# A change to a kernel

A Trainium2 kernel in raw Bass. Each change is traced through the code before it is run; then its result is given, and at the end why.

## The inputs

From the reference program:

~~~python
kernel_name = 'mk_perceiver_d2_seqx_r4_2c8ace'
~~~

The reference program's inputs, by name, type and shape:

~~~text
x: float32 [1, 128, 256]
ctx_768: float32 [1, 12544, 192]
mask_1x1xSxS2_bk0: bool [1, 1, 128, 12544]
L0_xattn_Wq: float32 [256, 256]
L0_xattn_bq: float32 [256]
L0_xattn_Wk: float32 [192, 256]
L0_xattn_bk: float32 [256]
L0_xattn_Wv: float32 [192, 256]
L0_xattn_bv: float32 [256]
L0_xattn_Wo: float32 [256, 256]
L0_xattn_bo: float32 [256]
L0_attn_Wk: float32 [64, 256]
L0_attn_Wv: float32 [64, 256]
L0_attn_Wq: float32 [64, 256]
L0_attn_Wg: float32 [1, 256]
L0_attn_bg: float32 [1]
L0_attn_Wo: float32 [256, 64]
L0_ffn_W1: float32 [1024, 256]
L0_ffn_b1: float32 [1024]
L0_ffn_W2: float32 [256, 1024]
L0_ffn_b2: float32 [256]
L1_xattn_ln_gamma: float32 [256]
L1_xattn_ln_beta: float32 [256]
L1_xattn_Wq: float32 [256, 1024]
L1_xattn_Wkv: float32 [192, 2048]
L1_xattn_Wo: float32 [1024, 256]
L1_xattn_bo: float32 [256]
L1_attn_Wq: float32 [256, 256]
L1_attn_Wk: float32 [256, 256]
L1_attn_Wv: float32 [256, 256]
L1_attn_Wo: float32 [256, 256]
L1_attn_alibi_slopes: float32 [16]
L1_attn_power: float32 [1]
L1_ffn_packed_weight: int32 [16384]
L1_ffn_weight_scale: float32 [1]
L1_ffn_bias: float32 [256]
~~~

## The kernel

This version passes the check below. Parts that the changes do not touch are left out, as marked.

~~~python
from contextlib import ExitStack
import numpy as np
import concourse.bass as bass
from concourse import mybir
F32 = mybir.dt.float32
F32R = mybir.dt.float32r
BF16 = mybir.dt.bfloat16
I32 = mybir.dt.int32
U8 = mybir.dt.uint8
ALU = mybir.AluOpType
ACT = mybir.ActivationFunctionType
AX_X = mybir.AxisListType.X
AX_XY = mybir.AxisListType.XY
P = 128
T = 128
C = 256
CKV = 192
S2 = 12544
H = 16
HQ = H * T
D0 = C // H
# ... lines 22 to 24 left out
FF = 4 * C
CH = 896
NCH = S2 // CH
TPC = CH // P
NB = CH // 2
HALVES = 2 * TPC
GROUPS = H // 2
NSUP = NCH // 2
CLAMP = 10000.0
# ... lines 34 to 40 stand in the diff
PAIRS = [(W_AH, X_AH), (W_AL, X_AH), (W_AH, X_AL), (W_BH, X_B), (W_BL, X_B)]
KEYS_AT = [0, 1, 2, 3]
VALUES_AT = [4, 5, 6, 7, 8, 9, 10]
K_ORDER = [1 + sorted(KEYS_AT + VALUES_AT).index(u) for u in KEYS_AT]
V_ORDER = [1 + sorted(KEYS_AT + VALUES_AT).index(u) for u in VALUES_AT]
# ... lines 46 to 55 left out
def perceiver(nc, a, out):
    with ExitStack() as ctx:
        S = Signals(nc, ctx)
        def sb(name, shape, dt=F32):
            return ctx.enter_context(nc.sbuf_tensor(name, shape, dt))
        ps = ctx.enter_context(nc.psum_tensor("ps", [P, 8, 512], F32))
        raw = sb("raw", [P, 2, CH])
        ct = sb("ct", [P, 2, 3, CH], F32R)
        hi_tmp = sb("hi_tmp", [P, CH], F32R)
        khl = sb("khl", [P, 2, 2, CH], F32R)
        ks = sb("ks", [P, 2 * GROUPS * CH], F32R)
        ks_v = ks[:, :].rearrange("p (b g n) -> p b g n", b=2, g=GROUPS)
        qs = sb("qs", [P, HQ], F32R)
        nm = sb("nm", [P, HQ])
        v17 = sb("v17", [P, 2 * TPC * H * 17])
        v17_v = v17[:, :].rearrange("p (b t h d) -> p b t h d", b=2, t=TPC, h=H)
        pr = sb("pr", [P, 4, 1024])
        pr_flat = pr[:, :, :].rearrange("p s n -> p (s n)")
        wk0 = sb("wk0", [P, 4, C], F32R)
# ... lines 75 to 82 stand in the diff
        kabs = nm[:, 0:2 * CH].rearrange("p (t n) -> p t n", t=2)
        ksq = pr_flat[:, 2048:2048 + 2 * CH].rearrange("p (t n) -> p t n", t=2)
        con = sb("con", [P, K_END])
        rows = sb("rows", [P, 7, C])
        x = sb("x", [P, C])
        xn = sb("xn", [P, C])
        xnT = sb("xnT", [P, 2, T])
        wq0 = sb("wq0", [P, 3, C])
        bk0 = sb("bk0", [P, 2])
        wo0 = sb("wo0", [P, 2, C])
# ... lines 93 to 98 left out
        expo = sb("expo", [P, 3])
        cm = sb("cm", [P, H])
        mx = sb("mx", [P, H])
        mhi = sb("mhi", [P, H], F32R)
        ml = sb("ml", [P, H, 32])
        qabs = sb("qabs", [P, 2])
        kmax = sb("kmax", [P, 2])
        bound = sb("bound", [P, 2])
        bsum = sb("bsum", [P, 1])
        clipf = sb("clipf", [1, 1], I32)
        cnt = sb("cnt", [P, 8])
        cf = sb("cf", [1, 3, 8])
        sup = sb("sup", [1, 2, 8], I32)
        wsum = sb("wsum", [P, 2])
        thr = sb("thr", [P, 4])
# ... lines 114 to 116 left out
        on = sb("on", [P, C])
        onT = sb("onT", [P, 2, T])
        a0w = sb("a0w", [P, 2, 3 * M0 + 1])
        a0wo = sb("a0wo", [M0, C])
        nbg = sb("nbg", [P, 1])
        g1 = sb("g1", [P, 4])
        b1c = sb("b1c", [P, FF // P])
        slp = sb("slp", [P, H + 1])
        fsc = sb("fsc", [P, 1])
        pk = sb("pk", [P, 2, 64], I32)
        ffw1 = ffw[:, 0:2048].rearrange("p (k n) -> p k n", k=2)
# ... lines 128 to 135 stand in the diff
        junk = pr_flat[:, 2 * CH:3 * CH]
        wv1raw = v17[:, 0:2048].rearrange("p (k n) -> p k n", k=2)
        v1 = v17[:, 0:2048].rearrange("p (b n) -> p b n", b=2)
        q1 = v17[:, 2048:2048 + INNER]
        enc = wq0[:, 0, 0:2 * 64].bitcast(I32).rearrange("p (k n) -> p k n", k=2)
        wtf = wq0[:, 1:3, :]
        mk4 = wraw[:, 0, :, :].rearrange("p k n -> p (k n)")[:, 0:2 * CH // 4].bitcast(I32)
        mq4 = wraw[:, 1, :, :].rearrange("p k n -> p (k n)")[:, 0:2 * CH // 4].bitcast(I32)
        mflat4 = v17[:, 0:S2 // 4].bitcast(I32)
        mk = mk4.bitcast(U8).rearrange("p (b t q) -> p b t q", b=2, t=TPC)
        mq = mq4.bitcast(U8).rearrange("p (b n) -> p b n", b=2)
        mflat = mflat4.bitcast(U8)
        ident = con[:, K_ID:K_ID + P]
        tri = con[:, K_TRI:K_TRI + P]
        ones = con[:, K_ONE:K_ONE + P]
        dist = con[:, K_DIST:K_DIST + P]
# ... lines 152 to 159 stand in the diff
        def _(sp):
            def load(dst, src, name):
                sp.dma_start(dst, src).then_inc(S[name], 16)
            def carry_wait():
                sp.sem_inc(S["carried"], 1)
            load(x[:, :], a["x"], "ld_x")
            load(con[:, :], a["constants"], "ld_con")
            load(wq0[:, 0:2, :], a["Wq0"].rearrange("(k p) n -> p k n", k=2), "ld_wq0")
            load(wq0[0:1, 2, :], a["bq0"], "ld_wq0")
            load(wraw[:, 0, :, :], a["Wk0"].rearrange("(k p) n -> p k n", k=2), "ld_wkv0")
            load(wraw[:, 1, :, :], a["Wv0"].rearrange("(k p) n -> p k n", k=2), "ld_wkv0")
            load(bk0[:, :], a["bk0"], "ld_wkv0")
            def load_max0(c, first):
                if not first:
                    sp.wait_ge(S["m0_split"], c)
                load(raw[:, 0, :], ctx_t[0:P, bass.ds(c * CH, CH)], "m0_raw")
                load(raw[0:64, 1, :], ctx_t[P:CKV, bass.ds(c * CH, CH)], "m0_raw")
            load_max0(0, True)
            load(mflat4, a["mask_q"], "ld_mask")
# ... lines 179 to 184 left out
            load(nbg[:, :], a["bg"].partition_broadcast(P).rearrange("p o n -> p (o n)"), "ld_small")
            load(b1c[:, :], a["b1"], "ld_small")
            load(slp[:, 0:H], a["slopes"].partition_broadcast(P).rearrange("p o n -> p (o n)"), "ld_small")
            load(slp[:, H:H + 1], a["power"].partition_broadcast(P).rearrange("p o n -> p (o n)"), "ld_small")
# ... lines 189 to 199 stand in the diff
                load(raw[:, 0, :], ctx_t[0:P, bass.ds(c * CH, CH)], "e0_raw")
                load(raw[0:64, 1, :], ctx_t[P:CKV, bass.ds(c * CH, CH)], "e0_raw")
                load(raw[64:P, 1, :], ctx_t[P:CKV, bass.ds(c * CH, CH)], "e0_raw")
            def stack_keys(c, b):
                sp.wait_ge(S["e0_klo"], 4 * c + 6)
                carry_wait()
                sp.wait_ge(S["e0_score"], HALVES * (c + 1))
                for slot, part in ((0, 0), (1, 0), (2, 1)):
                    for g in range(4):
                        sp.dma_start(ks_v[32 * slot:32 * slot + 32, b, g::4, :].bitcast(F32),
                                     khl[32 * g:32 * g + 32, part, :, :].bitcast(F32)
                                     ).then_inc(S[f"e0_keys{b}"], 16)
            sp.wait_ge(S["m0_split"], NCH)
            load_sum0(0)
            with sp.Fori(0, NCH - 2, 2) as c:
# ... lines 215 to 217 left out
            load_sum0(NCH - 1)
            stack_keys(NCH - 2, 0)
            stack_keys(NCH - 1, 1)
            sp.wait_ge(S["o0_read"], 1)
# ... lines 222 to 224 left out
            sp.wait_ge(S["y"], 3)
            load(wo1, a["Wo1"].rearrange("(k p) n -> p k n", k=8), "ld_wo1")
            load(aw, a["A1"].rearrange("(w k p) n -> p w k n", w=4, k=2), "ld_aw")
            sp.wait_ge(S["skips"], 1)
            sp.wait_ge(S["m1_start"], 1)
# ... lines 230 to 233 left out
            with sp.Fori(0, NSUP) as s:
                f, n = kept(sp, s)
                with sp.If(f > 0):
                    for b in range(2):
                        sp.wait_ge(S["m1_split"], 2 * n + b + 1)
                        load(raw[:, 0, :], ctx_t[0:P, bass.ds((2 * s + b) * CH, CH)], "m1_raw")
                        load(raw[0:64, 1, :], ctx_t[P:CKV, bass.ds((2 * s + b) * CH, CH)], "m1_raw")
                        sp.wait_ge(S["m1_negm"], 2 * n + b + 1)
                        load(mq4[:, b * CH // 4:(b + 1) * CH // 4], a["mask_q"][:, bass.ds((2 * s + b) * (CH // 4), CH // 4)], f"m1_mask{b}")
            sp.wait_ge(S["m1_end"], 1)
            with sp.Fori(0, NSUP) as s:
                f, n = kept(sp, s)
                with sp.If(f > 0):
                    for b in range(2):
                        c = 2 * s + b
                        sp.wait_ge(S["e1_split"], 2 * n + b + 1)
                        load(raw[:, 0, :], ctx_t[0:P, bass.ds(c * CH, CH)], "e1_raw")
                        load(raw[0:64, 1, :], ctx_t[P:CKV, bass.ds(c * CH, CH)], "e1_raw")
                        load(raw[64:P, 1, :], ctx_t[P:CKV, bass.ds(c * CH, CH)], "e1_raw")
                        sp.wait_ge(S["e1_masked"], HALVES * (2 * n + b) + HALVES)
                        carry_wait()
                        load(mk4.rearrange("p (b t q) -> p b t q", b=2, t=TPC)[:, b, :, :], a["mask_k"][bass.ds(c * CH, CH), :]
                             .rearrange("(t p) q -> p t q", p=P), f"e1_mask{b}")
            sp.wait_ge(S["x_done"], 1)
            sp.dma_start(out, x[:, :]).then_inc(S["stored"], 16)
            sp.wait_ge(S["stored"], 16)
        @block.gpsimd
        def _(pool):
            pool.sem_inc(S["m0_kabs"], 2)
            pool.sem_inc(S["e0_lo"], 1)
            pool.sem_inc(S["m1_negm"], 2)
            pool.sem_inc(S["e1_split"], 1)
            def carry_waits():
                nc.gpsimd.tensor_tensor(pause[:, 2:3], pause[:, 1:2], pause[:, 1:2], ALU.add)
            powers = [0]
            def power(x, exponent):
# ... lines 270 to 301 stand in the diff
                nc.gpsimd.tensor_tensor(ksq, kn[:, b, :, :].bitcast(F32), kn[:, b, :, :].bitcast(F32),
# ... lines 303 to 317 stand in the diff
                pool.wait_ge(S["e0_lo"], c + 1)
                carry_waits()
                nc.gpsimd.tensor_copy(ct[:, b, X_AH, :], raw[:, 0, :]).then_inc(S["e0_ahi"], 1)
                nc.gpsimd.tensor_copy(hi_tmp[:, :], raw[:, 1, :]).then_inc(S["hi_tmp"], 1)
                nc.gpsimd.tensor_copy(ct[0:64, b, X_B, :], raw[0:64, 1, :])
                pool.wait_ge(S["e0_ahi"], c + 1)
                nc.gpsimd.tensor_tensor(ct[:, b, X_AL, :], raw[:, 0, :], ct[:, b, X_AH, :].bitcast(F32),
                                        ALU.subtract).then_inc(S["e0_alo"], 1)
                pool.wait_ge(S["hi_tmp"], c + 1)
# ... lines 327 to 333 stand in the diff
            pool.wait_ge(S["thr"], 1)
            pool.wait_ge(S["ld_ffw"], 32)
            pool.wait_ge(S["o0_read"], 1)
            for k, w in ((0, ffw[:, 0:2048]), (1, ffw[:, 2048:4096])):
                nc.gpsimd.tensor_scalar(nm[:, :], w, thr[:, 2 + k:3 + k], None, ALU.is_lt).then_inc(S["tern"], 1)
                pool.wait_ge(S["tern"], 3 * k + 1)
                nc.gpsimd.tensor_scalar(w, w, thr[:, k:k + 1], None, ALU.is_gt).then_inc(S["tern"], 1)
                pool.wait_ge(S["tern"], 3 * k + 2)
                nc.gpsimd.tensor_tensor(w, w, nm[:, :], ALU.subtract).then_inc(S["tern"], 1)
                pool.wait_ge(S["tern"], 3 * k + 3)
            power(rstd[:, :], expo[:, 0:1])
            power(rstd[:, :], expo[:, 0:1])
            power(rstd[:, :], expo[:, 0:1])
            pool.wait_ge(S["power"], 6)
# ... lines 348 to 351 left out
            def kept(eng, s):
                f = eng.value_load(sup[0:1, 0, bass.ds(s, 1)], min_val=0, max_val=1)
                n = eng.value_load(sup[0:1, 1, bass.ds(s, 1)], min_val=0, max_val=NSUP)
                return f, n
            pool.wait_ge(S["m1_start"], 1)
            with pool.Fori(0, NSUP) as s:
                f, n = kept(pool, s)
                with pool.If(f > 0):
                    for b in range(2):
# ... lines 361 to 364 left out
                        nc.gpsimd.tensor_scalar(negm[:, b, :], mq[:, b, :], 1.0, BIG, ALU.subtract,
                                                ALU.mult).then_inc(S["m1_negm"], 1)
            pool.wait_ge(S["m1_end"], 1)
            with pool.Fori(0, NSUP) as s:
                f, n = kept(pool, s)
                with pool.If(f > 0):
                    for b in range(2):
# ... lines 372 to 381 left out
                        nc.gpsimd.tensor_tensor(ct[:, b, X_AL, :], raw[:, 0, :],
                                                ct[:, b, X_AH, :].bitcast(F32), ALU.subtract
                                                ).then_inc(S["e1_hi"], 1)
                        pool.wait_ge(S["e1_hi"], 3 * g + 3)
                        nc.gpsimd.tensor_tensor(ct[64:P, b, X_B, :], raw[64:P, 1, :],
                                                hi_tmp[64:P, :].bitcast(F32), ALU.subtract
                                                ).then_inc(S["e1_split"], 1)
            power(rstd[:, :], expo[:, 0:1])
            power(rstd[:, :], expo[:, 0:1])
        @block.scalar
        def _(act):
            act.sem_inc(S["m0_keys"], 4)
# ... lines 394 to 397 left out
            def transposed(tag, src, dst):
                act.wait_ge(S["turned"], turn(tag))
                nc.scalar.copy(dst, src).then_inc(S["turned_sb"], 1)
            def xnT_copy(tag):
                transposed(tag, ps[:, 0, 0:2 * T], xnT[:, :, :].rearrange("p k t -> p (k t)"))
            act.wait_ge(S["ld_wkv0"], 48)
            for w, i in ((wk0, 0), (wv0, 1)):
                nc.scalar.copy(w[:, W_AH, :], wraw[:, i, 0, :])
# ... lines 406 to 413 stand in the diff
                nc.scalar.copy(ct[:, b, X_AH, :], raw[:, 0, :])
                nc.scalar.copy(ct[0:64, b, X_B, :], raw[0:64, 1, :]).then_inc(S["m0_split"], 1)
            def keys_max0(c, b):
                act.wait_ge(S["m0_head"], H * c + H)
                act.wait_ge(S["m0_kabs"], c + 1)
                for i in range(4):
                    t, n = i // 2, i % 2
# ... lines 421 to 447 stand in the diff
                if stacked is not None and i == 0:
                    act.wait_ge(S[stacked[0]], stacked[1])
                nc.scalar.activation(khl[:, 0, t, n * NB:(n + 1) * NB], ps[:, 5 + i % 2, 0:NB], ACT.Identity,
# ... lines 451 to 456 stand in the diff
            def chunk0(c, b, i2, keys):
                for u in range(HALVES):
                    g = HALVES * c + u
                    act.wait_ge(S["e0_ok"], g + 1)
                    act.wait_ge(S["e0_pv"], g + 11)
                    nc.scalar.activation(pr[:, (HALVES * b + u) % 4, :], bank(2 * (u % 2), 2), ACT.Exp
# ... lines 463 to 466 left out
            with act.Fori(0, (NCH - 2) // 2) as i2:
                for b in range(2):
                    chunk0(2 * i2 + b, b, i2, True)
            chunk0(NCH - 2, 0, NSUP - 1, True)
            chunk0(NCH - 1, 1, NSUP - 1, False)
            act.wait_ge(S["e0_pv"], HALVES * NCH + 14)
            nc.scalar.copy(oacc[:, :, :].rearrange("p a q -> p (a q)"), ps[:, 4, :]).then_inc(S["o0_read"], 1)
# ... lines 474 to 482 left out
            nc.scalar.copy(on[:, 0:M0], ps[:, 1, 0:M0])
# ... lines 484 to 488 left out
            nc.scalar.activation(xn[:, 0:T], xn[:, 0:T], ACT.Exp).then_inc(S["ga_decay"], 1)
            act.wait_ge(S["ga_reads"], 1)
            nc.scalar.copy(onT[0:M0, 0, :], ps[0:M0, 6, 0:T]).then_inc(S["ga_reads_sb"], 1)
# ... lines 492 to 494 left out
            nc.scalar.copy(wv1[:, W_BH, :], wv1raw[:, 1, :]).then_inc(S["wv1_hi"], 1)
            xnT_copy("x3")
            act.wait_ge(S["q1_ps"], 1)
            nc.scalar.mul(q1, bank(1, 2), D1 ** -0.5).then_inc(S["q1"], 1)
            act.wait_ge(S["qa_ps"], 1)
            nc.scalar.copy(asp[:, 0, :], bank(0, 4)).then_inc(S["qa_hi"], 1)
            act.wait_ge(S["qb_ps"], 1)
            nc.scalar.copy(asp[:, 2, :], bank(4, 4)).then_inc(S["qb_hi"], 1)
# ... lines 503 to 507 left out
            with act.Fori(0, NSUP) as s:
                f, n = kept(act, s)
                with act.If(f > 0):
                    for b in range(2):
# ... lines 512 to 515 left out
                        nc.scalar.copy(ct[0:64, b, X_B, :], raw[0:64, 1, :]).then_inc(S["m1_split"], 1)
            act.wait_ge(S["m1_row"], 1)
            nc.scalar.copy(asp[64:96, 3, :], bank(0, 4)[64:96, :]).then_inc(S["a5_max"], 1)
            with act.Fori(0, NSUP) as s:
                f, n = kept(act, s)
                with act.If(f > 0):
                    for b in range(2):
                        g = 2 * n + b
                        for u in range(HALVES):
# ... lines 525 to 530 left out
                            if u % 2 == 0:
                                act.wait_ge(S["e1_vps"], TPC * g + u // 2 + 1)
# ... lines 533 to 538 left out
            nc.scalar.copy(v17[:, 0:H * 17].rearrange("p (h d) -> p h d", h=H)[:, :, 0:D0],
                           ps[:, 2, 0:C].rearrange("p (h d) -> p h d", h=H)).then_inc(S["sa_kv"], 1)
            act.wait_ge(S["sa_half"], 1)
            nc.scalar.activation(pr_flat[:, 0:HQ], pr_flat[:, 0:HQ], ACT.Ln).then_inc(S["sa_ln"], 1)
# ... lines 543 to 548 left out
        def _(dve):
            V = nc.vector
            steps = [0]
            def link(ins):
                steps[0] += 1
                ins.then_inc(S["dve_step"], 1)
                dve.wait_ge(S["dve_step"], steps[0])
            powers = [0]
            def on_pool(what):
                powers[0] += 1
                dve.sem_inc(S["to_power"], 1)
                dve.wait_ge(S["power"], powers[0])
            dve.sem_inc(S["m0_red"], 2)
            dve.sem_inc(S["m0_merge"], 1)
            dve.sem_inc(S["e0_v"], 1)
            dve.sem_inc(S["e0_klo"], 2)
# ... lines 565 to 568 left out
            def layernorm(tag):
                link(V.bn_stats(st6[:, :], x[:, :]))
                link(V.bn_aggr(mv[:, :], st6[:, :]))
                link(V.tensor_scalar(rstd[:, :], mv[:, 1:2], EPS_LN, None, ALU.add))
                on_pool("rstd")
                steps[0] += 1
                V.tensor_scalar(xn[:, :], x[:, :], mv[:, 0:1], rstd[:, 0:1], ALU.subtract, ALU.mult
# ... lines 576 to 580 left out
            def add_to_x(src, row=None):
                if row is not None:
                    link(V.tensor_tensor(x[:, :], x[:, :], rows[:, row, :], ALU.add))
                link(V.tensor_tensor(x[:, :], x[:, :], src, ALU.add))
# ... lines 585 to 587 left out
            V.memset(mx[:, :], -3.0e38).then_inc(S["mx0"], 1)
# ... lines 589 to 591 left out
            for w, i in ((wk0, 0), (wv0, 1)):
                V.tensor_tensor(w[:, W_AL, :], wraw[:, i, 0, :], w[:, W_AH, :].bitcast(F32), ALU.subtract)
                last = V.tensor_tensor(w[:, W_BL, :], wraw[:, i, 1, :], w[:, W_BH, :].bitcast(F32),
                                       ALU.subtract)
            last.then_inc(S["w0_lo"], 1)
            dve.wait_ge(S["ld_con"], 16)
# ... lines 598 to 624 stand in the diff
                link(V.tensor_copy(mhi[:, :], mx[:, :]))
                dve.wait_ge(S["ml0"], 1)
                link(V.tensor_copy(ml[:, :, 0], mhi[:, :].bitcast(F32)))
                link(V.tensor_tensor(ml[:, :, 1], mx[:, :], mhi[:, :].bitcast(F32), ALU.subtract))
                dve.sem_inc(S[lo_name], 1)
            link(V.tensor_scalar(mx[:, :], mx[:, :], CLAMP, -CLAMP, ALU.min, ALU.max))
            minus_max("m0_ml")
            dve.wait_ge(S["m0_kabs"], NCH + 2)
            for t in range(2):
                V.tensor_reduce(kmax[:, t:t + 1], kabs[:, t, :], AX_X, ALU.max).then_inc(S["kmaxs"], 1)
            dve.wait_ge(S["kmaxs"], 2)
# ... lines 636 to 670 stand in the diff
                for u in range(HALVES):
                    k = HALVES * c + u
                    z = u % 2
                    s = bank(2 * z, 2)
                    with dve.If(clip > 0):
                        dve.wait_ge(S["e0_score"], k + 29)
                        V.scalar_tensor_tensor(s, nm[:, 1024 * z:1024 * z + 1024], CLAMP, s, ALU.add, ALU.min
                                               ).then_inc(S["clip_min"], 1)
                        dve.wait_ge(S["clip_min"], k + 1)
                        V.scalar_tensor_tensor(s, nm[:, 1024 * z:1024 * z + 1024], -CLAMP, s, ALU.add, ALU.max
# ... lines 681 to 686 left out
                    if nxt:
                        if u - 1 in KEYS_AT:
                            key_block_lo(c + 1, KEYS_AT.index(u - 1))
# ... lines 690 to 692 left out
            with dve.Fori(0, NCH - 2, 2) as c:
                for b in range(2):
                    chunk0(c + b, b, True)
            chunk0(NCH - 2, 0, True)
# ... lines 697 to 781 left out
            with dve.Fori(0, NSUP) as s:
                f, n = kept(dve, s)
                with dve.If(f > 0):
                    for b in range(2):
# ... lines 786 to 788 left out
                        for h in range(H):
# ... lines 790 to 792 left out
                            nc.vector.tensor_tensor_reduce(
# ... lines 794 to 797 left out
                                accum_out=cm[:, h:h + 1]).then_inc(S["m1_red"], 1)
                        dve.wait_ge(S["m1_red"], H * g + H + 32)
                        V.tensor_tensor(mx[:, :], mx[:, :], cm[:, :], ALU.max).then_inc(S["m1_merge"], 1)
# ... lines 801 to 804 left out
            def mask_and_sum(k, b, u):
# ... lines 806 to 812 left out
                V.tensor_tensor(acc, acc, pr[:, (HALVES * b + u) % 4, :], ALU.add).then_inc(S["e1_sum"], 1)
# ... lines 814 to 888 left out
            link(V.tensor_scalar(xn[:, :], xn[:, :], rstd[:, 0:1], None, ALU.mult))
            dve.sem_inc(S["to_turn"], 1)
            dve.wait_ge(S["y"], 6)
            add_to_x(ps[:, 3, 0:C], R_FB)
            dve.sem_inc(S["x_done"], 1)
        @block.tensor
        def _(pe):
            mm = nc.tensor.matmul
            pe.sem_inc(S["m0_proj"], 8)
            pe.sem_inc(S["m0_head"], 32)
            pe.sem_inc(S["e0_proj"], 22)
# ... lines 900 to 910 left out
            def from_xT(dst, xT, w, name):
                for k in range(2):
                    last = mm(dst, xT[:, k, :], w[:, k, :], start=(k == 0), stop=(k == 1))
                last.then_inc(S[name], 1)
# ... lines 915 to 927 stand in the diff
                    mm(dst, wq0[:, k, t * P:(t + 1) * P], xnT[:, k, :], start=(k == 0), stop=False)
                last = mm(dst, wq0[0:1, 2, t * P:(t + 1) * P], ones[0:1, :], start=False, stop=True)
            last.then_inc(S["qs_ps"], 1)
            def project_max0(c, b, blocks=range(4)):
                if 0 in blocks:
                    pe.wait_ge(S["m0_split"], c + 1)
                for i in blocks:
                    t, n = i // 2, i % 2
                    pe.wait_ge(S["m0_keys"], 4 * c + i + 1)
                    dst = ps[:, 4 + i, 0:NB]
                    mm(dst, wk0[:, W_AH, t * P:(t + 1) * P], ct[:, b, X_AH, n * NB:(n + 1) * NB],
                       start=True, stop=False)
                    mm(dst, wk0[0:64, W_BH, t * P:(t + 1) * P], ct[0:64, b, X_B, n * NB:(n + 1) * NB],
                       start=False, stop=True).then_inc(S["m0_proj"], 1)
            def heads_max0(c, b, heads):
                for h in heads:
                    t = h // 8
                    if h % 8 == 0:
                        pe.wait_ge(S["m0_keys"], 4 * c + 2 * t + 6)
                    pe.wait_ge(S["m0_red"], H * c + h + 1)
                    for n in range(2):
                        last = mm(ps[:, 2 * (h % 2) + n, 0:NB], qn[:, h, :],
                                  kn[:, b, t, n * NB:(n + 1) * NB], start=True, stop=True)
# ... lines 951 to 957 stand in the diff
                    heads_max0(c, b, range(3 * i, 3 * i + 3))
                    project_max0(c + 1, 1 - b, [i])
                heads_max0(c, b, range(12, H))
            with pe.Fori(0, NCH - 2, 2) as c:
# ... lines 962 to 968 stand in the diff
                    pe.wait_ge(S["e0_lo"], c + 2)
                pe.wait_ge(S["e0_klo"], 4 * c + i + 1)
                dst = ps[:, 5 + i % 2, 0:NB]
                for j, (w, xx) in enumerate(PAIRS):
                    last = mm(dst, wk0[:, w, t * P:(t + 1) * P], ct[:, b, xx, n * NB:(n + 1) * NB],
                              start=(j == 0), stop=(j == 4))
                last.then_inc(S["e0_proj"], 1)
            def values0(c, b, t):
                pe.wait_ge(S["e0_v"], TPC * c + t + 1)
                for j, (w, xx) in enumerate(PAIRS):
                    last = mm(ps[:, 7, 0:C], ct[:, b, xx, t * P:(t + 1) * P], wv0[:, w, :],
                              start=(j == 0), stop=(j == 4))
                last.then_inc(S["e0_proj"], 1)
            def scores0(c, b, u):
                z, t = u % 2, u // 2
                pe.wait_ge(S["e0_exp"], HALVES * c + u + 1)
                for k in range(4):
                    gg = 4 * z + k
                    last = mm(ps[:, 2 * z + k // 2, (k % 2) * 256:(k % 2) * 256 + 256],
                              ks_v[:, b, gg, t * P:(t + 1) * P], qs[:, gg * 256:gg * 256 + 256],
                              start=True, stop=True)
                last.then_inc(S["e0_score"], 1)
            def weigh0(c, b, u):
                z, t = u % 2, u // 2
                pe.wait_ge(S["e0_exp"], HALVES * c + u + 3)
                pe.wait_ge(S["e0_v"], TPC * c + t + 2)
                for k in range(8):
                    h = 8 * z + k
                    j = h % 4
                    last = mm(ps[32 * j:32 * j + 17, 4, (h // 4) * T:(h // 4 + 1) * T],
                              v17_v[:, b, t, h, :], pr[:, (HALVES * b + u) % 4, k * T:(k + 1) * T],
# ... lines 1000 to 1027 stand in the diff
            scores0(0, 0, 0)
            def step0(c, b, u, nxt, last):
                if u + 1 < HALVES:
                    scores0(c, b, u + 1)
                elif not last:
                    scores0(c + 1, 1 - b, 0)
                if nxt and u in KEYS_AT:
                    project0(c + 1, 1 - b, KEYS_AT.index(u))
                if nxt and u in VALUES_AT:
                    values0(c + 1, 1 - b, VALUES_AT.index(u))
# ... lines 1038 to 1047 left out
            with pe.Fori(0, (NCH - 2) // 2) as i2:
                for b in range(2):
                    round0(2 * i2 + b, b, i2, True)
            round0(NCH - 2, 0, NSUP - 1, False)
            for u in range(1, HALVES):
                step0(NCH - 1, 1, u, False, True)
            weigh0(NCH - 1, 1, HALVES - 1)
            pe.wait_ge(S["mask_sum"], NSUP)
            pe.wait_ge(S["e0_klo"], 4 * NCH + 2)
            mm(ps[:, 5, 0:NSUP], ones, cnt[:, 0:NSUP], start=True, stop=True).then_inc(S["cnt_ps"], 1)
# ... lines 1058 to 1082 left out
            mm(ps[0:M0, 6, 0:T], on[:, 0:M0], xn[:, 0:T], start=True, stop=True).then_inc(S["ga_reads"], 1)
            pe.wait_ge(S["ga_reads_sb"], 1)
            mm(ps[:, 7, 0:C], onT[0:M0, 0, :], a0wo[:, :], start=True, stop=True).then_inc(S["y"], 1)
# ... lines 1086 to 1126 left out
            with pe.Fori(0, NSUP) as s:
                f, n = kept(pe, s)
                with pe.If(f > 0):
                    for b in range(2):
                        g = 2 * n + b
                        pe.wait_ge(S["m1_split"], g + 2)
                        for h in range(H):
                            pe.wait_ge(S["m1_red"], H * g + h + 31)
                            for j in range(2):
                                dst = ps[:, 2 * (h % 2) + j, 0:NB]
# ... lines 1137 to 1160 left out
            def values1(g, b, t):
                pe.wait_ge(S["e1_v"], TPC * g + t + 1)
# ... lines 1163 to 1167 left out
            def weigh1(g, b, u):
                z, t = u % 2, u // 2
                pe.wait_ge(S["e1_masked"], HALVES * g + u + 29)
                pe.wait_ge(S["e1_v"], TPC * g + t + 2)
# ... lines 1172 to 1240 left out
def kernel(**inputs):
# ... lines 1242 to 1252 left out
    where = np.arange(P)
    feed = {
        "x": at("x")[0],
        "ctxT": at("ctx_768")[0].T,
        "mask_q": np.ascontiguousarray(mask).view(np.int32),
        "mask_k": np.ascontiguousarray(mask.T).view(np.int32),
        "Wq0": at("L0_xattn_Wq"), "bq0": row(at("L0_xattn_bq")),
        "Wk0": padded(at("L0_xattn_Wk")), "Wv0": padded(at("L0_xattn_Wv")),
        "bk0": at("L0_xattn_bk").reshape(2, P).T,
# ... lines 1262 to 1265 left out
        "A0": np.concatenate([at("L0_attn_Wk").T, at("L0_attn_Wg").T, at("L0_attn_Wv").T,
                              at("L0_attn_Wq").T], axis=1),
        "A0o": at("L0_attn_Wo").T, "bg": row(at("L0_attn_bg")),
        "b1": at("L0_ffn_b1").reshape(FF // P, P).T,
        "W1T": at("L0_ffn_W1").T, "W2T": at("L0_ffn_W2").T,
        "slopes": row(at("L1_attn_alibi_slopes")), "power": row(at("L1_attn_power")),
        "fscale": row(at("L1_ffn_weight_scale")),
        "packed": at("L1_ffn_packed_weight").reshape(64, C).T,
        "Wq1": at("L1_xattn_Wq"),
        "Wkt1": np.concatenate([wk1t, wk1t[:, P:CKV]], axis=1),
        "Wv1": padded(wkv1[:, INNER:]),
        "Wo1": at("L1_xattn_Wo"),
        "A1": np.concatenate([at("L1_attn_Wq").T, at("L1_attn_Wk").T, at("L1_attn_Wv").T,
                              at("L1_attn_Wo").T], axis=0),
# ... lines 1280 to 1286 stand in the diff
    a = {k: nc.dram_tensor("in_" + k, v.shape, mybir.dt.from_np(v.dtype), kind="ExternalInput").ap()
         for k, v in feed.items()}
    out = nc.dram_tensor("out", (1, T, C), F32, kind="ExternalOutput").ap()
    perceiver(nc, a, out[0])
    r = run_bass_kernel_spmd(nc, [{"in_" + k: v for k, v in feed.items()}], core_ids=[0])
    return r.results[0]["out"]
~~~

## The check

Each version is built for the chip and then run in the instruction-level simulator with its race detector on. The run must end, and the outputs must be finite and agree with the reference within bounds. A version can fail by a data race, a semaphore race, a deadlock, NaN or inf, wrong values, a read of memory that it has not written, or a refusal by the build. The simulator fills memory that was never written with NaN and refuses most reads of bytes that still belong to an earlier tile.

## Change 1, to the kernel above

~~~diff
--- before.py
+++ after.py
@@ -34,7 +34,8 @@
 EPS_LN = 1e-5
 BIG = 1.0e30
 K_ID, K_TRI, K_ONE, K_DIST, K_SEL, K_HEAD = 0, 128, 256, 384, 512, 640
-K_END = 648
+K_PAR = 648
+K_END = 650
 R_BV0, R_BO0, R_B2, R_GAM, R_BET, R_BO1, R_FB = range(7)
 W_AH, W_AL, W_BH, W_BL = range(4)
 X_AH, X_AL, X_B = range(3)
@@ -75,8 +76,11 @@
         wv0 = sb("wv0", [P, 4, C], F32R)
         ffw = sb("ffw", [P, 4096])
         wraw = sb("wraw", [P, 2, 2, C])
-        qn = ks[:, 0:HQ].rearrange("p (h q) -> p h q", h=H)
-        kn = ks[:, HQ:HQ + 4 * CH].rearrange("p (b t n) -> p b t n", b=2, t=2)
+        k0_at = 2 * GROUPS * CH - HQ - 4 * CH
+        qn = ks[:, k0_at:k0_at + HQ].rearrange("p (h q) -> p h q", h=H)
+        kn = ks[:, k0_at + HQ:].rearrange("p (b t n) -> p b t n", b=2, t=2)
+        qp = ks[:, k0_at - 8 * T:k0_at].rearrange("p (l t e q) -> p l t e q", l=2, t=2, e=2)
+        qp_raw = pr_flat[:, 0:4 * T].rearrange("p (t e q) -> p t e q", t=2, e=2)
         asp = ks[:, 0:4 * HQ].rearrange("p (w n) -> p w n", w=4)
         wv1 = ks[:, 4 * HQ:4 * HQ + 4 * INNER].rearrange("p (w n) -> p w n", w=4)
         x5 = khl[:, 0, :, :]
@@ -128,8 +132,6 @@
         ffw2 = ffw[:, 2048:4096].rearrange("p (k n) -> p k n", k=8)
         wo1 = ffw[:, 0:2048].rearrange("p (k n) -> p k n", k=8)
         aw = ffw[:, 2048:4096].rearrange("p (w k n) -> p w k n", w=4, k=2)
-        wqp = pr_flat.rearrange("p (k n) -> p k n", k=2)
-        wqp_b = ffw[0:1, 0:HQ]
         wq1 = pr_flat[:, 0:2048].rearrange("p (k n) -> p k n", k=2)
         wkt = pr_flat[:, 2048:4096].rearrange("p (k n) -> p k n", k=8)
         negm = pr_flat[:, 0:2 * CH].rearrange("p (b n) -> p b n", b=2)
@@ -152,8 +154,6 @@
         headsel = con[:, K_HEAD:K_HEAD + 8]
         def bank(b, n=1):
             return ps[:, b:b + n, :].rearrange("p b n -> p (b n)")
-        def lo_rows(k):
-            return k.rearrange("p (g e s f d) -> p g e s f d", g=GROUPS, e=2, s=4, f=2)
         ctx_t = a["ctxT"]
         block = ctx.enter_context(nc.Block())
         @block.sync
@@ -189,11 +189,19 @@
             load(fsc[:, :], a["fscale"].partition_broadcast(P).rearrange("p o n -> p (o n)"), "ld_small")
             load(pk[:, :, :], a["packed"].rearrange("(k p) n -> p k n", k=2), "ld_small")
             load_max0(1, False)
-            sp.wait_ge(S["qs_hi"], 1)
+            sp.wait_ge(S["qp"], 1)
+            qs_v = qs[:, :].rearrange("p (t g n) -> p t g n", t=2, g=4)
+            for slot, part in ((0, 0), (1, 1), (2, 0)):
+                for g in range(4):
+                    sp.dma_start(qs_v[32 * slot:32 * slot + 32, :, g, :].bitcast(F32),
+                                 qp[32 * g:32 * g + 32, part].rearrange("p t e q -> p t (e q)").bitcast(F32)
+                                 ).then_inc(S["qs_rows"], 16)
+            load_max0(2, False)
+            load_max0(3, False)
             sp.wait_ge(S["mask_sum"], NSUP)
             load(ffw1, a["W1T"].rearrange("(k p) n -> p k n", k=2), "ld_ffw")
             load(ffw2, a["W2T"].rearrange("(k p) n -> p k n", k=8), "ld_ffw")
-            with sp.Fori(2, NCH) as c:
+            with sp.Fori(4, NCH) as c:
                 load_max0(c, False)
             def load_sum0(c):
                 sp.wait_ge(S["e0_lo"], c + 1)
@@ -270,32 +278,17 @@
                 powers[0] += 1
                 pool.wait_ge(S["to_power"], powers[0])
                 nc.gpsimd.tensor_tensor(x, x, exponent, ALU.pow).then_inc(S["power"], 1)
-            nc.gpsimd.memset(wqp, 0.0).then_inc(S["wqp_zero"], 1)
-            nc.gpsimd.memset(wqp_b, 0.0).then_inc(S["wqp_zero"], 1)
-            nc.gpsimd.memset(kabs, 0.0).then_inc(S["kabs_zero"], 1)
-            pool.wait_ge(S["wqp_zero"], 2)
-            pool.wait_ge(S["kabs_zero"], 1)
-            nc.gpsimd.memset(ks[96:P, HQ + 4 * CH:].bitcast(F32), 1.0).then_inc(S["ks_ones"], 1)
-            pool.wait_ge(S["ks_ones"], 1)
             nc.gpsimd.memset(expo[:, 0:1], -0.5).then_inc(S["expo"], 1)
             nc.gpsimd.memset(expo[:, 1:3], 0.5).then_inc(S["expo"], 1)
             nc.gpsimd.memset(pause[:, 1:2], 0.0).then_inc(S["expo"], 1)
+            nc.gpsimd.memset(kabs, 0.0).then_inc(S["kabs_zero"], 1)
             pool.wait_ge(S["expo"], 3)
             power(rstd[:, :], expo[:, 0:1])
-            pool.wait_ge(S["wqp_zero"], 2)
-            pool.wait_ge(S["ld_wq0"], 32)
-            for e in range(2):
-                for slot in range(3):
-                    for k in range(2):
-                        nc.gpsimd.tensor_copy(
-                            lo_rows(wqp[:, k, :])[:, :, e, slot, e, :],
-                            wq0[:, k, :].rearrange("p (g e d) -> p g e d", g=GROUPS, e=2)[:, :, e, :])
-                    last = nc.gpsimd.tensor_copy(
-                        lo_rows(wqp_b)[:, :, e, slot, e, :],
-                        wq0[0:1, 2, :].rearrange("p (g e d) -> p g e d", g=GROUPS, e=2)[:, :, e, :])
-            last.then_inc(S["wqp"], 1)
             pool.wait_ge(S["kabs_zero"], 1)
-            pool.wait_ge(S["qs_ps"], 1)
+            pool.wait_ge(S["power"], 1)
+            nc.gpsimd.memset(ks[96:P, 0:k0_at - 8 * T].bitcast(F32), 1.0).then_inc(S["ks_ones"], 1)
+            pool.wait_ge(S["ks_ones"], 1)
+            pool.wait_ge(S["kabs_zero"], 1)
             def key_maxima(c, b):
                 pool.wait_ge(S["m0_keys"], 4 * c + 8)
                 pool.wait_ge(S["m0_kabs"], c + 2)
@@ -303,15 +296,6 @@
                                         ALU.mult).then_inc(S["m0_ksq"], 1)
                 pool.wait_ge(S["m0_ksq"], c + 1)
                 nc.gpsimd.tensor_tensor(kabs, kabs, ksq, ALU.add).then_inc(S["m0_kabs"], 1)
-            with pool.Fori(0, NCH, 2) as c:
-                for b in range(2):
-                    key_maxima(c + b, b)
-            power(kmax[:, :], expo[:, 1:3])
-            pool.wait_ge(S["m0_red"], H * NCH + 2)
-            pool.wait_ge(S["m0_kabs"], NCH + 2)
-            pool.wait_ge(S["power"], 2)
-            nc.gpsimd.memset(ks[96:P, 0:HQ + 4 * CH].bitcast(F32), 1.0).then_inc(S["ks_ones"], 1)
-            pool.wait_ge(S["ks_ones"], 2)
             def split0(c, b):
                 pool.wait_ge(S["e0_raw"], 48 * (c + 1))
                 pool.wait_ge(S["e0_proj"], 11 * c + 11)
@@ -327,7 +311,24 @@
                 pool.wait_ge(S["e0_alo"], c + 1)
                 nc.gpsimd.tensor_tensor(ct[64:P, b, X_B, :], raw[64:P, 1, :], hi_tmp[64:P, :].bitcast(F32),
                                         ALU.subtract).then_inc(S["e0_lo"], 1)
-            with pool.Fori(0, NCH, 2) as c:
+            with pool.Fori(0, NCH - 2, 2) as c:
+                for b in range(2):
+                    key_maxima(c + b, b)
+            key_maxima(NCH - 2, 0)
+            pool.wait_ge(S["m0_kabs"], NCH + 1)
+            pool.wait_ge(S["m0_proj"], 4 * (NCH - 1) + 8)
+            split0(0, 0)
+            pool.wait_ge(S["e0_lo"], 2)
+            key_maxima(NCH - 1, 1)
+            power(kmax[:, :], expo[:, 1:3])
+            pool.wait_ge(S["m0_proj"], 4 * NCH + 8)
+            split0(1, 1)
+            pool.wait_ge(S["m0_red"], H * NCH + 2)
+            pool.wait_ge(S["m0_kabs"], NCH + 2)
+            pool.wait_ge(S["e0_lo"], 3)
+            nc.gpsimd.memset(ks[96:P, k0_at - 8 * T:].bitcast(F32), 1.0).then_inc(S["ks_ones"], 1)
+            pool.wait_ge(S["ks_ones"], 2)
+            with pool.Fori(2, NCH, 2) as c:
                 for b in range(2):
                     split0(c + b, b)
             power(rstd[:, :], expo[:, 0:1])
@@ -406,8 +407,6 @@
                 last = nc.scalar.copy(w[:, W_BH, :], wraw[:, i, 1, :])
             last.then_inc(S["w0_hi"], 1)
             xnT_copy("x0")
-            act.wait_ge(S["qs_ps"], 1)
-            nc.scalar.mul(qs[0:96, :], bank(0, 4)[0:96, :], D0 ** -0.5).then_inc(S["qs_hi"], 1)
             def split_max0(c, b):
                 act.wait_ge(S["m0_raw"], 32 * (c + 1))
                 act.wait_ge(S["m0_proj"], 4 * c + 4)
@@ -421,27 +420,31 @@
                     act.wait_ge(S["m0_proj"], 4 * c + i + 9)
                     nc.scalar.activation(kn[:, b, t, n * NB:(n + 1) * NB], ps[:, 4 + i, 0:NB], ACT.Identity,
                                          bias=bk0[:, t:t + 1]).then_inc(S["m0_keys"], 1)
+            def mask_sums(pairs):
+                act.wait_ge(S["ld_mask"], 16)
+                for s in pairs:
+                    nc.scalar.activation(ffw[:, 2048:2048 + 2 * CH], mflat[:, 2 * CH * s:2 * CH * (s + 1)],
+                                         ACT.Copy, accum_out=cnt[:, s:s + 1]).then_inc(S["mask_sum"], 1)
+                    act.wait_ge(S["mask_sum"], s + 1)
             split_max0(0, 0)
             keys_max0(0, 0)
-            act.wait_ge(S["ld_mask"], 16)
-            act.wait_ge(S["qs_ps"], 1)
-            for s in range(NSUP):
-                nc.scalar.activation(ffw[:, 2048:2048 + 2 * CH], mflat[:, 2 * CH * s:2 * CH * (s + 1)],
-                                     ACT.Copy, accum_out=cnt[:, s:s + 1]).then_inc(S["mask_sum"], 1)
-                act.wait_ge(S["mask_sum"], s + 1)
             split_max0(1, 1)
+            mask_sums(range(0, 4))
             keys_max0(1, 1)
+            split_max0(2, 0)
+            mask_sums(range(4, NSUP))
+            keys_max0(2, 0)
+            split_max0(3, 1)
             act.wait_ge(S["ld_ffw"], 32)
             for k in range(2):
                 nc.scalar.activation(pr_flat[:, 0:2048], ffw[:, 2048 * k:2048 * k + 2048], ACT.Abs,
                                      accum_out=wsum[:, k:k + 1]).then_inc(S["wsum"], 1)
                 act.wait_ge(S["wsum"], k + 1)
-            with act.Fori(2, NCH, 2) as c:
+            keys_max0(3, 1)
+            with act.Fori(4, NCH, 2) as c:
                 for b in range(2):
                     split_max0(c + b, b)
                     keys_max0(c + b, b)
-            act.wait_ge(S["m0_row"], 1)
-            nc.scalar.copy(qs[96:P, :], bank(0, 4)[96:P, :]).then_inc(S["qs_max"], 1)
             def key_block_hi(c, i, proj, stacked):
                 t, n = i // 2, i % 2
                 act.wait_ge(S["e0_proj"], proj)
@@ -451,6 +454,8 @@
                                      bias=bk0[:, t:t + 1]).then_inc(S["e0_khi"], 1)
             for i in range(4):
                 key_block_hi(0, i, 22 + i + 1, None)
+            act.wait_ge(S["m0_row"], 1)
+            nc.scalar.copy(qs[96:P, :], bank(0, 4)[96:P, :]).then_inc(S["qs_max"], 1)
             act.wait_ge(S["nm_row"], 1)
             act.wait_ge(S["kmax"], 1)
             nc.scalar.copy(nm[:, :], bank(0, 4)).then_inc(S["nm"], 1)
@@ -598,27 +603,53 @@
             V.tensor_copy(selr[:, :], con[:, K_SEL:K_SEL + P]).then_inc(S["selr"], 1)
             dve.wait_ge(S["qs_ps"], 1)
             for t in range(2):
-                link(V.tensor_scalar(xn[:, t * T:(t + 1) * T], ps[:, 4, t * T:(t + 1) * T], D0 ** -0.5, None,
-                                     ALU.mult))
-                link(V.tensor_reduce(qabs[:, t:t + 1], xn[:, t * T:(t + 1) * T], AX_X, ALU.max,
-                                     apply_absolute_value=True))
-                last = V.tensor_tensor(qn[:, 8 * t:8 * t + 8, :],
-                                       xn[:, t * T:(t + 1) * T].unsqueeze(1).to_broadcast([P, 8, T]),
+                qt = xn[:, t * T:(t + 1) * T]
+                link(V.tensor_scalar(qt, ps[:, 4, t * T:(t + 1) * T], D0 ** -0.5, None, ALU.mult))
+                last = V.tensor_tensor(qn[:, 8 * t:8 * t + 8, :], qt.unsqueeze(1).to_broadcast([P, 8, T]),
                                        con[:, K_HEAD:K_HEAD + 8].unsqueeze(2).to_broadcast([P, 8, T]),
                                        ALU.mult)
             last.then_inc(S["qn"], 1)
-            dve.wait_ge(S["qs_hi"], 1)
-            V.scalar_tensor_tensor(qs[32:64, :], bank(0, 4)[32:64, :], D0 ** -0.5, qs[32:64, :].bitcast(F32),
-                                   ALU.mult, ALU.subtract).then_inc(S["qs_lo"], 1)
+            for t in range(2):
+                qt = xn[:, t * T:(t + 1) * T]
+                link(V.tensor_reduce(qabs[:, t:t + 1], qt, AX_X, ALU.max, apply_absolute_value=True))
+                link(V.tensor_tensor(qp_raw[:, t], qt.unsqueeze(1).to_broadcast([P, 2, T]),
+                                     con[:, K_PAR:K_PAR + 2].unsqueeze(2).to_broadcast([P, 2, T]), ALU.mult))
+            link(V.tensor_copy(qp[:, 0], qp_raw))
+            link(V.tensor_tensor(qp[:, 1], qp_raw, qp[:, 0].bitcast(F32), ALU.subtract))
+            dve.sem_inc(S["qp"], 1)
             dve.wait_ge(S["mx0"], 1)
-            with dve.Fori(0, NCH) as c:
+            def reduce_head(c, h):
+                dve.wait_ge(S["m0_head"], H * c + h + 33)
+                V.tensor_reduce(cm[:, h:h + 1], ps[:, 2 * (h % 2):2 * (h % 2) + 2, 0:NB], AX_XY,
+                                ALU.max).then_inc(S["m0_red"], 1)
+            def merge_max0(c):
+                dve.wait_ge(S["m0_red"], H * c + H + 2)
+                V.tensor_tensor(mx[:, :], mx[:, :], cm[:, :], ALU.max).then_inc(S["m0_merge"], 1)
+            with dve.Fori(0, NCH - 1) as c:
                 dve.wait_ge(S["m0_merge"], c + 1)
                 for h in range(H):
-                    dve.wait_ge(S["m0_head"], H * c + h + 33)
-                    V.tensor_reduce(cm[:, h:h + 1], ps[:, 2 * (h % 2):2 * (h % 2) + 2, 0:NB], AX_XY,
-                                    ALU.max).then_inc(S["m0_red"], 1)
-                dve.wait_ge(S["m0_red"], H * c + H + 2)
-                V.tensor_tensor(mx[:, :], mx[:, :], cm[:, :], ALU.max).then_inc(S["m0_merge"], 1)
+                    reduce_head(c, h)
+                merge_max0(c)
+            def key_block_lo(c, i):
+                t, n = i // 2, i % 2
+                dve.wait_ge(S["e0_khi"], 4 * c + i + 1)
+                V.scalar_tensor_tensor(khl[:, 1, t, n * NB:(n + 1) * NB], ps[:, 5 + i % 2, 0:NB],
+                                       bk0[:, t:t + 1], khl[:, 0, t, n * NB:(n + 1) * NB].bitcast(F32),
+                                       ALU.add, ALU.subtract).then_inc(S["e0_klo"], 1)
+            dve.wait_ge(S["mask_sum"], NSUP)
+            V.memset(v17_v[:, :, :, :, D0], 1.0).then_inc(S["v_ones"], 1)
+            dve.wait_ge(S["v_ones"], 1)
+            dve.wait_ge(S["m0_merge"], NCH)
+            for h in range(H):
+                reduce_head(NCH - 1, h)
+                if h in (2, 4, 6, 8):
+                    key_block_lo(0, h // 2 - 1)
+                if h >= H - TPC:
+                    t = h - (H - TPC)
+                    dve.wait_ge(S["e0_proj"], 22 + 4 + t + 1)
+                    V.tensor_copy(v17_v[:, 0, t, :, 0:D0], ps[:, 7, 0:C].rearrange("p (h d) -> p h d", h=H)
+                                  ).then_inc(S["e0_v"], 1)
+            merge_max0(NCH - 1)
             dve.wait_ge(S["m0_merge"], NCH + 1)
             def minus_max(lo_name):
                 link(V.tensor_scalar(mx[:, :], mx[:, :], -1.0, None, ALU.mult))
@@ -636,35 +667,19 @@
             on_pool("kmax")
             link(V.tensor_tensor(bound[:, :], kmax[:, :], qabs[:, :], ALU.mult))
             dve.sem_inc(S["kmax"], 1)
-            dve.wait_ge(S["bound_ps"], 1)
-            link(V.tensor_reduce(bsum[:, :], ps[:, 5, 0:2], AX_X, ALU.max))
+            dve.wait_ge(S["sums_ps"], 1)
+            link(V.tensor_reduce(bsum[:, :], ps[:, 4, 0:2], AX_X, ALU.max))
             link(V.tensor_scalar(bsum[:, :], bsum[:, :], 0.99 * CLAMP, None, ALU.is_lt))
             link(V.tensor_scalar(clipf[:, :], bsum[0:1, :], -1.0, 1.0, ALU.mult, ALU.add))
-            dve.wait_ge(S["wsum_ps"], 1)
-            link(V.tensor_scalar(thr[:, 0:2], ps[:, 6, 0:2], 1.0 / (FF * C), EPS_LN, ALU.mult, ALU.add))
+            link(V.tensor_scalar(thr[:, 0:2], ps[:, 4, 2:4], 1.0 / (FF * C), EPS_LN, ALU.mult, ALU.add))
             link(V.tensor_scalar(thr[:, 2:4], thr[:, 0:2], -0.5, None, ALU.mult))
             link(V.tensor_scalar(thr[:, 0:2], thr[:, 0:2], 0.5, None, ALU.mult))
             dve.sem_inc(S["thr"], 1)
-            dve.wait_ge(S["mask_sum"], NSUP)
-            V.memset(v17_v[:, :, :, :, D0], 1.0).then_inc(S["v_ones"], 1)
             clip = dve.value_load(clipf[0:1, 0:1], min_val=0, max_val=1)
-            def key_block_lo(c, i):
-                t, n = i // 2, i % 2
-                dve.wait_ge(S["e0_khi"], 4 * c + i + 1)
-                V.scalar_tensor_tensor(khl[:, 1, t, n * NB:(n + 1) * NB], ps[:, 5 + i % 2, 0:NB],
-                                       bk0[:, t:t + 1], khl[:, 0, t, n * NB:(n + 1) * NB].bitcast(F32),
-                                       ALU.add, ALU.subtract).then_inc(S["e0_klo"], 1)
             def value_tile(c, b, t, proj):
                 dve.wait_ge(S["e0_proj"], proj)
                 dve.wait_ge(S["e0_pv"], HALVES * c)
                 V.tensor_copy(v17_v[:, b, t, :, 0:D0], ps[:, 7, 0:C].rearrange("p (h d) -> p h d", h=H)
-                              ).then_inc(S["e0_v"], 1)
-            dve.wait_ge(S["v_ones"], 1)
-            for i in range(4):
-                key_block_lo(0, i)
-            for t in range(TPC):
-                dve.wait_ge(S["e0_proj"], 22 + 4 + t + 1)
-                V.tensor_copy(v17_v[:, 0, t, :, 0:D0], ps[:, 7, 0:C].rearrange("p (h d) -> p h d", h=H)
                               ).then_inc(S["e0_v"], 1)
             dve.wait_ge(S["nm"], 1)
             def chunk0(c, b, nxt):
@@ -915,13 +930,7 @@
             pe.wait_ge(S["ld_con"], 16)
             transposes("x0", xn)
             pe.wait_ge(S["turned_sb"], turn("x0"))
-            pe.wait_ge(S["wqp"], 1)
             pe.wait_ge(S["ld_wq0"], 32)
-            for h in range(H):
-                dst = ps[:, h // 4, (h % 4) * T:(h % 4 + 1) * T]
-                for k in range(2):
-                    mm(dst, wqp[:, k, h * P:(h + 1) * P], xnT[:, k, :], start=(k == 0), stop=False)
-                mm(dst, wqp_b[:, h * P:(h + 1) * P], ones[0:1, :], start=False, stop=True)
             for t in range(2):
                 dst = ps[:, 4, t * T:(t + 1) * T]
                 for k in range(2):
@@ -951,7 +960,6 @@
                     last.then_inc(S["m0_head"], 1)
             pe.wait_ge(S["w0_hi"], 1)
             pe.wait_ge(S["qn"], 1)
-            pe.wait_ge(S["qs_lo"], 1)
             project_max0(0, 0)
             def chunk_max0(c, b):
                 for i in range(4):
@@ -962,7 +970,6 @@
                 for b in range(2):
                     chunk_max0(c + b, b)
             chunk_max0(NCH - 2, 0)
-            heads_max0(NCH - 1, 1, range(H))
             def project0(c, b, i):
                 t, n = i // 2, i % 2
                 if i == 0:
@@ -1000,28 +1007,32 @@
                               start=False, stop=True, skip_group_check=True)
                 last.then_inc(S["e0_pv"], 1)
             pe.wait_ge(S["w0_lo"], 1)
+            for h in range(H):
+                heads_max0(NCH - 1, 1, [h])
+                if h == 1:
+                    pe.wait_ge(S["m0_keys"], 4 * NCH + 4)
+                if h in (1, 3, 5, 7):
+                    project0(0, 0, h // 2)
+                if h >= 8 and h - 8 < TPC:
+                    values0(0, 0, h - 8)
             pe.wait_ge(S["m0_ml"], 1)
             for h in range(H):
                 last = mm(ps[96:P, h // 4, (h % 4) * T:(h % 4 + 1) * T], ml[:, h, :], ident,
                           start=True, stop=True)
             last.then_inc(S["m0_row"], 1)
-            pe.wait_ge(S["m0_keys"], 4 * NCH + 4)
             pe.wait_ge(S["kmax"], 1)
-            mm(ps[:, 5, 0:2], ones, bound[:, :], start=True, stop=True).then_inc(S["bound_ps"], 1)
+            mm(ps[:, 4, 0:2], ones, bound[:, :], start=True, stop=True)
             pe.wait_ge(S["wsum"], 2)
-            mm(ps[:, 6, 0:2], ones, wsum[:, :], start=True, stop=True).then_inc(S["wsum_ps"], 1)
+            mm(ps[:, 4, 2:4], ones, wsum[:, :], start=True, stop=True).then_inc(S["sums_ps"], 1)
             pe.wait_ge(S["selr"], 1)
             pe.wait_ge(S["qs_max"], 1)
+            pe.wait_ge(S["qs_rows"], 192)
             for k in range(4):
                 last = mm(ps[:, k, :], selr[:, :], qs[:, 512 * k:512 * k + 512], start=True, stop=True)
             last.then_inc(S["nm_row"], 1)
             pe.wait_ge(S["zero"], 1)
+            pe.wait_ge(S["thr"], 1)
             mm(ps[:, 4, :], zero[:, 0:P], zero[:, :], start=True, stop=True)
-            pe.wait_ge(S["thr"], 1)
-            for i in range(4):
-                project0(0, 0, i)
-            for t in range(TPC):
-                values0(0, 0, t)
             pe.wait_ge(S["nm"], 1)
             pe.wait_ge(S["ks_ones"], 2)
             pe.wait_ge(S["e0_keys0"], 192)
@@ -1280,7 +1291,8 @@
         "constants": np.concatenate([
             where[:, None] == where[None, :], where[:, None] <= where[None, :], np.ones((P, P)),
             np.abs(where[:, None] - where[None, :]), np.repeat(where[:, None] >= 96, P, axis=1),
-            where[:, None] // D0 == np.arange(8)[None, :]], axis=1).astype(np.float32),
+            where[:, None] // D0 == np.arange(8)[None, :],
+            where[:, None] // D0 % 2 == np.arange(2)[None, :]], axis=1).astype(np.float32),
     }
     feed = {k: np.ascontiguousarray(v) for k, v in feed.items()}
     nc = bacc.Bacc("TRN2", target_bir_lowering=False, num_devices=1)
~~~

### Trace

1. Hunks, in the diff's order.
- `K_PAR` added; `con` grows to 650 columns.
- `qn`, `kn` move to the end of `ks`; new `qp` (in `ks`) and `qp_raw` (in `pr_flat`).
- `wqp`, `wqp_b`, `lo_rows` removed.
- SP: waits `qp`, issues 12 DMAs `qp`→`qs[0:96]` on `qs_rows`; loads 2 and 3 peeled.
- Pool: `wqp` work removed; both `ks` ones-memsets get new ranges; `split0(0,0)`, `split0(1,1)` move ahead of the second memset.
- ACT: `qs_hi` removed; mask sums split; chunks 2 and 3 peeled; `qs_max` copy moves after `key_block_hi`.
- DVE: builds `qp`; chunk 13's reductions interleave with `key_block_lo(0,·)` and value copies; sums read from bank 4 on `sums_ps`.
- PE: `wqp` matmuls and the `qs_lo` wait removed; chunk 13's heads interleave with `project0`/`values0`; waits `qs_rows`, `thr`.
- Host: two parity columns.

2. Layout. `ks` has 2·8·896 = 14336 columns; `k0_at` = 14336−2048−3584 = 8704. `qp` is 7680..8704, `qn` 8704..10752, `kn` 10752..14336. `ks_v` b=0 is 0..7168, b=1 is 7168..14336. `stack_keys(0,0)` writes b=0, partitions 0..95, and touches none of the three. `con` grows by 8 bytes; some allocations are left out, so no total can be formed.

3. Values in `qs`. Key group `g::4` of tile t is gg = 4t+g; `qs_v[.., t, g, :]` is columns gg·256. Rows 32g..32g+31 hold two heads, and `K_PAR` masks by `p // 16 % 2`, one head per e. Key slots are hi, hi, lo; query slots `(0,0),(1,1),(2,0)` are hi, lo, hi. Both DMA sides are [32, 2, 256] and bitcast to F32, so no cast occurs on the SP queue. Twelve DMAs give 192, the value PE waits for. The arithmetic agrees.

4. First writers. `qp_raw` is written for both t under `link` before `tensor_copy(qp[:, 0], qp_raw)`; both halves of `qp` are linked before `sem_inc(S["qp"])`. All operands are SBUF starting at partition 0. Does ACT's `Abs` into `pr_flat[:, 0:2048]` clobber `qp_raw`? ACT waits `ld_ffw` 32, and SP issues those loads after `wait_ge(S["qp"], 1)`. Ordered.

5. Removed waits. `qs_lo` and `qs_hi` guarded banks 0–3 holding the `wqp` product, now gone; bank 0's `xnT` read is covered by `turned_sb`. Pool's `qs_ps` wait guarded `ksq` against `wqp`. Bank 4: both DVE reads are linked before `qn` increments, and PE waits `qn` before `project_max0(0, 0)`. Nothing is left exposed by these removals.

6. Early ACT/SP cycle? `load_max0(2)` needs `m0_split` 2 (after `split_max0(1,1)`), `load_max0(3)` needs 3 (after `split_max0(2,0)`), then `mask_sum` 7, reached by `mask_sums(range(4, NSUP))` without any later load. `keys_max0(2,0)` needs `m0_head` 48 and `m0_kabs` 3, from chunk 0 only. `split_max0(3,1)` needs `m0_raw` 128 and `m0_proj` 16. `ld_ffw` follows. The loops resume at 4 on both engines: c=4 waits `m0_split` 4, c=8 waits 8, c=13 waits 13. No cycle.

7. Pool tail. `m0_proj` 60 = 8+4·13 means chunk 12's projections are finished, so `ct[:, 0]` is free for `split0(0,0)`. `e0_raw` 48 needs `m0_split` 14, given by `split_max0(13,1)`, which needs `m0_proj` 56. `key_maxima(13,1)` needs `m0_keys` 60; `keys_max0(13,1)` needs `m0_kabs` 14 and `m0_head` 224, both reached earlier. `split0(1,1)` follows `m0_proj` 64 = 8+56. `ct` is safe in both halves.

8. Chunk 13 interleave. `project0` writes banks 5/6 and `values0` bank 7 after `m0_keys` 60 = 4+56, the last ACT read of banks 4–7. `project0` i waits `e0_klo` i+1 (primed 2): i=2 at h=5 needs DVE's block 0 from h=2; i=3 at h=7 needs block 1 from h=4. `values0` t at h=8+t waits `e0_v` t+1 (primed 1): t=1 at h=9 needs DVE's copy 0, made after `reduce_head(13, 9)`, whose head PE has just issued; t=6 at h=14 needs copy 5 at h=14; copy 6 at h=15 waits `e0_proj` 33 = 22+11. The `v17` memset and copies follow `mask_sum` 7, so `mflat` is dead. This section runs through.

9. Bank 4 sums. Two `start=True` matmuls write columns 0:2 and 2:4; the Trainium skill, "PSUM — Partial Sum Buffer", states that the flag clears bits, not data, and that matmuls complete in program order, so `sums_ps` covers both. The zeroing matmul waits `thr`, raised after both linked reads. Closed.

10. Who overwrites `qp` after the DMAs read it? `stack_keys(1,1)` covers 7168.. on partitions 0..95; it waits `e0_klo` 10, which DVE gives after `nm`, downstream of PE's `wait_ge(S["qs_rows"], 192)`. That writer is ordered, also against `qn` and `kn`.

11. The second writer is `memset(ks[96:P, k0_at - 8 * T:]..., 1.0)`, partitions 96..127, columns 7680 onward. The three g=3 DMAs read `qp[96:128, part]`, columns 7680..8704: the same bytes. Is the memset ordered after their completion? Pool's waits before it include `m0_keys` 60, `m0_proj` 64, `e0_raw` 96, `e0_proj` 22 (primed), `to_power` 2, `m0_red` 226, `m0_kabs` 16, `e0_lo` 3. The only printed wait on `qs_rows` is PE's, placed after `kmax` and `qs_max`. PE increments after that wait include `nm_row`, `e0_score`, `e0_pv` and `e0_proj` above 33; Pool waits for none of PE's increments after that wait before the memset. `load_sum0(1)` needs only `e0_lo` 2 in its printed line; the order inside SP's loop body is left out.

12. Does queue order close it? Later loads on `m0_raw` and `e0_raw` come from the same SP queue and Pool observes them. The Trainium skill, "DMA: Bandwidth & Descriptors", says that within one queue of one DMA engine an earlier descriptor has finished reading when a later one completes, so 128-partition loads spread over all 16 engines make real damage unlikely. The same page warns that completion is not FIFO per issuing engine, that nothing orders DMAs across engines, and that the completion semaphore is the ordering a kernel author has. By semaphores, the read on `qs_rows` and the Pool write are unordered on every schedule.

13. Weighing. No deadlock, wrong layout, unwritten read or illegal operand turned up. One hazard stands: Pool's second ones-memset against the DMA reads of `qp[96:128]`, with no chain through `qs_rows`. In time the two lie far apart, so values would probably stay right; the outcome turns on whether the detector credits same-queue ordering. The forecast is a reported data race at that memset, with a pass as the alternative.

Verdict before the run: it fails with a data race (chance of passing: 30 in 100).

### Result

The version passed the check.

## Why change 1 passed

A near version failed with a data race:

~~~text
PsumBankConflict: PSUM bank conflict (core 0): DVE READ(ps) and the earlier PE WRITE(ps) both use PSUM bank 4, partitions 0-31, and nothing orders them: the earlier instruction is PE instruction #641 and engine DVE is only synchronized with PE instructions through #640.
Prior Instruction I-4364 :  PE Matmult wait:S[wsum]>=2 out=[dt.float32@ps_set+2050:[[4096, 128], [1, 2]]] in=[dt.float32@wsum_set:[[2, 128], [1, 2]], dt.float32@con_set+256:[[650, 128], [1, 128]]] start_tensor_calc=True stop_tensor_calc=True tile_size=(128, 128) tile_position=(0, 0)  update:S[wsum_ps]++1
[cut]
~~~

From that version to this one:

~~~diff
--- before.py
+++ after.py
@@ -668,9 +668,8 @@
             link(V.tensor_tensor(bound[:, :], kmax[:, :], qabs[:, :], ALU.mult))
             dve.sem_inc(S["kmax"], 1)
-            dve.wait_ge(S["bound_ps"], 1)
+            dve.wait_ge(S["sums_ps"], 1)
             link(V.tensor_reduce(bsum[:, :], ps[:, 4, 0:2], AX_X, ALU.max))
             link(V.tensor_scalar(bsum[:, :], bsum[:, :], 0.99 * CLAMP, None, ALU.is_lt))
             link(V.tensor_scalar(clipf[:, :], bsum[0:1, :], -1.0, 1.0, ALU.mult, ALU.add))
-            dve.wait_ge(S["wsum_ps"], 1)
             link(V.tensor_scalar(thr[:, 0:2], ps[:, 4, 2:4], 1.0 / (FF * C), EPS_LN, ALU.mult, ALU.add))
             link(V.tensor_scalar(thr[:, 2:4], thr[:, 0:2], -0.5, None, ALU.mult))
@@ -1023,7 +1022,7 @@
             last.then_inc(S["m0_row"], 1)
             pe.wait_ge(S["kmax"], 1)
-            mm(ps[:, 4, 0:2], ones, bound[:, :], start=True, stop=True).then_inc(S["bound_ps"], 1)
+            mm(ps[:, 4, 0:2], ones, bound[:, :], start=True, stop=True)
             pe.wait_ge(S["wsum"], 2)
-            mm(ps[:, 4, 2:4], ones, wsum[:, :], start=True, stop=True).then_inc(S["wsum_ps"], 1)
+            mm(ps[:, 4, 2:4], ones, wsum[:, :], start=True, stop=True).then_inc(S["sums_ps"], 1)
             pe.wait_ge(S["selr"], 1)
             pe.wait_ge(S["qs_max"], 1)
~~~

The likeliest break is bank 4, which now takes both small sums. The line that keeps it right is `dve.wait_ge(S["sums_ps"], 1)`, raised by the second matmul, `mm(ps[:, 4, 2:4], ones, wsum[:, :], ...)`. The rule comes from the Trainium skill, "PSUM — Partial Sum Buffer": guard by bank and quadrant, not by address; matmuls complete in program order, so one increment covers both.

The near version waited on `bound_ps`, raised by the first matmul (likely #640). DVE then likely read `ps[:, 4, 0:2]` while I-4364, #641, wrote at `ps_set+2050` (4·512+2). The columns differ, the bank is the same, and message and page agree. Before the change the two sums sat in banks 5 and 6, so separate waits sufficed.

The memset of `ks[96:P, k0_at - 8 * T:]` over `qp` has no printed chain through `qs_rows`. It follows Pool's `wait_ge(S["e0_raw"], 48 * (c + 1))`. The Trainium skill, "DMA: Bandwidth & Descriptors", says each DMA engine's increment lands only after that engine's earlier writes. Those later loads span 128 or 64 partitions, so all 16 engines post, and the full count implies the `qp` copies finished. That the detector credits this is inferred from the pass; on the chip, not run.

The trace in hindsight. Step 12 went wrong: "By semaphores, the read on `qs_rows` and the Pool write are unordered on every schedule." It applied the warning that completion is not FIFO without working out its case, a later one-engine DMA against an earlier 16-engine one. Here `load(raw[:, 0, :], ...)` and the two 64-partition loads in `load_sum0` each use 16 engines and are issued from SP after the 12 `qp` DMAs. `load_sum0(1)` waits `e0_lo` 2, so `e0_raw` 48 cannot be filled by a later chunk. The step had the read-order fact and still set it aside, and it missed the strongly ordered increment. Step 13 then ranked this as a standing race; the passing version has the same lines and no race was reported. Step 9 named `sums_ps` correctly but argued only from written-bits and completion order, never from the bank rule that the near version broke. The counts in steps 2 to 8 hold on recount.

To carry over. Before calling a write over a DMA's source unordered, check whether the writer waits for the full count of a later DMA from the same queue that uses all 16 engines. When two matmul results move into one PSUM bank and quadrant, check that the first read waits on the last matmul into them, or that the later matmul waits for that read.
